# A change to a kernel

A Trainium2 kernel in raw Bass. Each change is traced through the code before it is run; then its result is given, and at the end why.

## The inputs

From the reference program:

~~~python
kernel_name = 'mk_xattn_seq_d4_seqx_r8_a71ed6'
~~~

The reference program's inputs, by name, type and shape:

~~~text
x: float32 [8, 256, 128]
ctx_1024: float32 [8, 256, 128]
mask_1x1xSxS2_ik0: int32 [1, 1, 256, 256]
mask_1x1xSxS2_if1: int32 [1, 1, 256, 256]
L0_xattn_wq_s: float32 [128, 128]
L0_xattn_bq_s: float32 [128]
L0_xattn_wk_s: float32 [128, 128]
L0_xattn_bk_s: float32 [128]
L0_xattn_wv_s: float32 [128, 128]
L0_xattn_bv_s: float32 [128]
L0_xattn_wo_s: float32 [128, 128]
L0_xattn_bo_s: float32 [128]
L0_xattn_wq_c: float32 [128, 128]
L0_xattn_bq_c: float32 [128]
L0_xattn_wk_c: float32 [128, 128]
L0_xattn_bk_c: float32 [128]
L0_xattn_wv_c: float32 [128, 128]
L0_xattn_bv_c: float32 [128]
L0_xattn_wo_c: float32 [128, 128]
L0_xattn_bo_c: float32 [128]
L0_xattn_ff1_w: float32 [128, 512]
L0_xattn_ff1_b: float32 [512]
L0_xattn_ff2_w: float32 [512, 128]
L0_xattn_ff2_b: float32 [128]
L0_xattn_ln1_g: float32 [128]
L0_xattn_ln1_b: float32 [128]
L0_xattn_ln2_g: float32 [128]
L0_xattn_ln2_b: float32 [128]
L0_xattn_ln3_g: float32 [128]
L0_xattn_ln3_b: float32 [128]
L1_xattn_Wq1: float32 [16, 128, 8]
L1_xattn_Wk1: float32 [16, 128, 8]
L1_xattn_Wv1: float32 [16, 128, 8]
L1_xattn_Wq2: float32 [16, 128, 8]
L1_xattn_Wk2: float32 [16, 128, 8]
L1_xattn_Wv2: float32 [16, 128, 8]
L1_xattn_ln1_g: float32 [128]
L1_xattn_ln1_b: float32 [128]
L1_xattn_ln2_g: float32 [128]
L1_xattn_ln2_b: float32 [128]
L1_xattn_ln3_g: float32 [128]
L1_xattn_ln3_b: float32 [128]
L1_xattn_fc1_w: float32 [128, 128]
L1_xattn_fc1_b: float32 [128]
L1_xattn_fc2_w: float32 [128, 128]
L1_xattn_fc2_b: float32 [128]
L2_xattn_e_wq: float32 [128, 128]
L2_xattn_e_wk: float32 [128, 128]
L2_xattn_e_wv: float32 [128, 128]
L2_xattn_e_wm: float32 [128, 128]
L2_xattn_e_w1: float32 [128, 256]
L2_xattn_e_w2: float32 [256, 128]
L2_xattn_e_g1: float32 [128]
L2_xattn_e_b1: float32 [128]
L2_xattn_e_g2: float32 [128]
L2_xattn_e_b2: float32 [128]
L2_xattn_d_wq0: float32 [128, 128]
L2_xattn_d_wk0: float32 [128, 128]
L2_xattn_d_wv0: float32 [128, 128]
L2_xattn_d_wm0: float32 [128, 128]
L2_xattn_d_wq1: float32 [128, 128]
L2_xattn_d_wk1: float32 [128, 128]
L2_xattn_d_wv1: float32 [128, 128]
L2_xattn_d_wm1: float32 [128, 128]
L2_xattn_d_w1: float32 [128, 256]
L2_xattn_d_w2: float32 [256, 128]
L2_xattn_d_g0: float32 [128]
L2_xattn_d_b0: float32 [128]
L2_xattn_d_g1: float32 [128]
L2_xattn_d_b1: float32 [128]
L2_xattn_d_g2: float32 [128]
L2_xattn_d_b2: float32 [128]
L3_xattn_sa_ln_g: float32 [128]
L3_xattn_sa_ln_b: float32 [128]
L3_xattn_sa_in_w: float32 [384, 128]
L3_xattn_sa_in_b: float32 [384]
L3_xattn_sa_out_w: float32 [128, 128]
L3_xattn_sa_out_b: float32 [128]
L3_xattn_ca_q_ln_g: float32 [128]
L3_xattn_ca_q_ln_b: float32 [128]
L3_xattn_ca_kv_ln_g: float32 [128]
L3_xattn_ca_kv_ln_b: float32 [128]
L3_xattn_ca_in_w: float32 [384, 128]
L3_xattn_ca_in_b: float32 [384]
L3_xattn_ca_out_w: float32 [128, 128]
L3_xattn_ca_out_b: float32 [128]
L3_xattn_moe_ln_g: float32 [128]
L3_xattn_moe_ln_b: float32 [128]
L3_xattn_router_w: float32 [8, 128]
L3_xattn_router_b: float32 [8]
L3_xattn_e_fc1_w: float32 [8, 512, 128]
L3_xattn_e_fc1_b: float32 [8, 512]
L3_xattn_e_fc2_w: float32 [8, 128, 512]
L3_xattn_e_fc2_b: float32 [8, 128]
~~~

## The kernel

This version passes the check below. Parts that the changes do not touch are left out, as marked.

~~~python
import concourse.bass as bass
from concourse import mybir
from contextlib import ExitStack
import numpy as np
BATCHES, SEQ, D = 8, 256, 128
HEADS, HD = 16, 8
LHEADS, LHD = 8, 16
EXPERTS, DFF = 8, 512
# ... lines 9 to 15 stand in the diff
LAST_STREAMS = BATCHES // NB - ROUNDS * STREAMS
GROUP = 4
GROUPS = HEADS // GROUP
PV_ROWS = 32
PAIRS = GROUP * NB
P_TILES = 3
TILES = PAIRS // 2
# ... lines 23 to 28 stand in the diff
MATS = [
    [("L0_q", 128), ("L0_k", 128), ("L0_v", 128), ("L0_o", 128), ("L0_cq", 128), ("L0_ck", 128), ("L0_cv", 128),
     ("L0_co", 128), ("L0_f1", 512), ("L0_f2", 512)],
    [("L1_q", 128), ("L1_k", 128), ("L1_v", 128), ("L1_cq", 128), ("L1_ck", 128), ("L1_cv", 128), ("L1_f1", 128),
     ("L1_f2", 128)],
    [("E_q", 128), ("E_k", 128), ("E_v", 128), ("E_m", 128), ("E_f1", 256), ("E_f2", 256),
     ("S_q", 128), ("S_k", 128), ("S_v", 128), ("S_m", 128), ("C_q", 128), ("C_k", 128), ("C_v", 128), ("C_m", 128),
# ... lines 36 to 43 stand in the diff
        ("L3_bq", 1), ("L3_bk", 1), ("L3_bv", 1), ("L3_cbq", 1), ("L3_cbk", 1), ("L3_cbv", 1),
        ("L3_g1", 1), ("L3_b1", 1), ("L3_g2", 1), ("L3_b2", 1), ("L3_gk", 1), ("L3_bkv", 1), ("L3_g3", 1), ("L3_b3", 1),
        ("M_fb1", EXPERTS * DFF // 128)]
# ... lines 47 to 52 left out
LASTS = {
    "load": [("SP", 0.5), ("WAIT", 2.0)], "turn": [("PE", 0.4), ("ACT", 0.5)], "stats": [("DVE", 0.7), ("POOL", 0.9)],
    "normalise": [("DVE", 0.5)], "affine": [("POOL", 1.5)], "plus": [("DVE", 1.2)], "rowmask": [("DVE", 0.7)],
    "qkv": [("PE", 1.4), ("DVE", 1.5), ("DMA", 6.5), ("WAIT", 1.7)], "lengths": [("PE", 0.5), ("DVE", 1.6), ("DMA", 0.6), ("WAIT", 1.7)],
    "maxima": [("PE", 0.45), ("DVE", 1.15)], "neg_split": [("POOL", 0.8)],
    "negatives": [("PE", 0.1), ("ACT", 0.4), ("DMA", 0.6), ("WAIT", 1.7)],
    "exps": [("PE", 0.45), ("ACT", 1.1)], "values": [("PE", 1.05), ("ACT", 0.35)], "out_rows": [("PE", 0.3), ("DVE", 0.4)],
    "out_turn": [("PE", 0.4), ("ACT", 0.5)], "out_product": [("PE", 0.5), ("DVE", 0.8)], "addz": [("DVE", 0.3)],
    "up": [("PE", 1.0), ("ACT", 0.5)], "down": [("PE", 1.0), ("DVE", 0.8)],
    "lin_qkv": [("PE", 1.4), ("DVE", 0.7), ("ACT", 0.6), ("DVE", 0.7)], "lin_kv": [("PE", 0.6), ("DVE", 0.4)],
    "lin_out": [("PE", 0.8), ("DVE", 0.8)], "logits": [("PE", 0.3), ("DVE", 1.0), ("ACT", 0.3)],
# ... lines 64 to 70 stand in the diff
AHEAD = {}
LAG = 30
def hops_of(kind, p):
    hops = LASTS["plus" if kind == "affine" and p["plus"] else kind]
    if kind in ("maxima", "exps") and p["mask"] in (0, 1):
        return [(hops[0][0], 2 * hops[0][1]), *hops[1:]]
    return hops
def lasts(kind, p):
    return sum(t + HOP for _, t in hops_of(kind, p))
def places(entries):
    at, out = 0, {}
    for name, n in entries:
        out[name] = (at, n)
        at += n
    return out, at
MAT_AT, MAT_COLS = places([e for part in MATS for e in part])
PART_ENDS = [sum(n for part in MATS[:i + 1] for _, n in part) for i in range(len(MATS))]
COL_AT, COL_COLS = places(COLS)
ROW_AT, ROW_COLS = places(ROWS)
PART_OF = {name: i for i, part in enumerate(MATS) for name, _ in part}
def uses(kind, p):
    if kind == "turn":
        return {"turned": 1}, [("turned", 1)]
    if kind == "stats":
# ... lines 95 to 142 left out
    if kind == "logits":
        return {"route_read": 1, "gate_diff": 1, "gate_exp": 1}, [("route_read", 1)]
    if kind == "gates":
# ... lines 146 to 151 stand in the diff
        n, w = {}, []
        if p["e"] < EXPERTS:
            n["prob"] = CHUNKS
        if p["e"] >= 1:
            n["expert_mixed"] = 1
            w.append(("expert_mixed", 1))
        return n, w
    if kind == "double":
        return {"doubled": 1}, []
    return {}, []
def stream_steps():
    out = []
    def add(kind, name, needs=None, **p):
        out.append((kind, name, p, needs if needs is not None else [out[-1][1]] if out else []))
    def attention(n, q_from, kv_from, w, bias, mask, lengths, needs, rows=()):
        add("qkv", n, needs, q_from=q_from, kv_from=kv_from, w_names=w, bias=bias, lengths=lengths, mask=mask)
        if lengths:
            add("lengths", f"{n}l")
        before = [f"{n}l"] if lengths else [n]
        for g in range(GROUPS + 4):
            for k in range(TILES):
                if g < GROUPS:
                    add("maxima", f"{n}m{g}/{k}", before, attn=n, g=g, k=k, mask=mask, lengths=lengths)
                    before = [f"{n}m{g}/{k}"]
                    if k == TILES - 2 and g >= 2:
                        before = [*before, f"{n}n{g - 2}"]
                e = g - 2
                if 0 <= e < GROUPS:
                    needs = [f"{n}e{e}/{k - 1}"] if k else [f"{n}n{e}"]
                    former = (e * TILES + k - P_TILES) // TILES
                    if former >= 0:
                        needs.append(f"{n}v{former}")
                    add("exps", f"{n}e{e}/{k}", needs, attn=n, g=e, k=k, mask=mask)
                e = g - 1
                if k == 0 and 0 <= e < GROUPS:
                    add("neg_split", f"{n}s{e}", [f"{n}m{e}/{TILES - 1}"], attn=n, g=e, mask=mask)
                    needs = [f"{n}s{e}"] + [f"{n}e{e - 2}/0"] * (e >= 2) + [f"{n}n{e - 1}"] * (e >= 1)
                    add("negatives", f"{n}n{e}", needs, attn=n, g=e, mask=mask)
            e = g - 4
            if 0 <= e < GROUPS:
                needs = [f"{n}v{e}"] + ([f"{n}r{e - 1}"] if e else list(rows))
                add("out_rows", f"{n}r{e}", needs, attn=n, g=e, mask=mask, lengths=lengths)
            e = g - 3
            if 0 <= e < GROUPS:
                needs = [f"{n}e{e}/{TILES - 1}"] + [f"{n}r{e - 1}"] * (e >= 1) + [f"{n}v{e - 1}"] * (e >= 1)
                add("values", f"{n}v{e}", needs, attn=n, g=e, mask=mask)
    def norm(n, src, needs=None):
        add("stats", f"{n}s", needs, src=src)
        add("normalise", n, src=src)
    def project(n, wo, bv, bo, acc):
        add("out_turn", f"{n}t", [f"a{n[1:]}r{GROUPS - 1}"], bv=bv, of="out_scaled")
# ... lines 203 to 206 left out
    def linear(n, q, kv, w_names, needs, room=(), target=()):
        add("lin_qkv", f"{n}q", needs, q=q, kv=kv, w_names=w_names)
        add("lin_kv", f"{n}k")
        add("lin_out", f"{n}o")
# ... lines 211 to 218 stand in the diff
    add("turn", "h1", src="XH", dst="XT", g=("L0_g1", "L0_b1"), after=("norm", "n0"))
    add("affine", "f0", ["n0"], g="L0_g1", b="L0_b1", dst="X", plus=None)
    attention("a1", "XT", "CT", ("L0_cq", "L0_ck", "L0_cv"), ("L0_cbq", "L0_cbk"), 1, False, ["h1", "c"], ["f0"])
    project("o1", wo="L0_co", bv="L0_cbv", bo="L0_cbo", acc="R")
    norm("n1", "R")
    add("turn", "h2", src="XH", dst="XT", g=("L0_g2", "L0_b2"), after=("norm", "n1"))
    add("affine", "f1", ["n1"], g="L0_g2", b="L0_b2", dst="X", plus=None)
    feed_forward("ff0", "XT", ["h2"], w1="L0_f1", b1="L0_fb1", w2="L0_f2", b2="L0_fb2", chunks=4, mask=None)
    norm("n2", "R", ["ff0", "f1"])
    add("turn", "x1", src="XH", dst="XT", g=("L0_g3", "L0_b3"), after=("norm", "n2"))
    add("affine", "f2", ["n2"], g="L0_g3", b="L0_b3", dst="X", plus=None)
    add("rowmask", "m0", ["f2"], dst="M0", kv=False)
    attention("a2", "XT", "XT", ("L1_q", "L1_k", "L1_v"), (None, None), "causal", True, ["x1"], ["m0"])
    add("addz", "z0", [f"a2r{GROUPS - 1}"])
    norm("n3", "R")
    add("turn", "y1", src="XH", dst="XT", g=("L1_g1", "L1_b1"), after=("norm", "n3"))
    add("affine", "f3", ["n3"], g="L1_g1", b="L1_b1", dst="X", plus=None)
    add("rowmask", "m1", dst="M1", kv=True)
    add("turn", "cm", src="CM", dst="CMT", g=None, after=("rowmask", "m1"))
    attention("a3", "XT", "CMT", ("L1_cq", "L1_ck", "L1_cv"), (None, None), None, True, ["y1", "cm"])
    add("addz", "z1", [f"a3r{GROUPS - 1}"])
    norm("n4", "R")
    add("turn", "y2", src="XH", dst="XT", g=("L1_g2", "L1_b2"), after=("norm", "n4"))
    add("affine", "f4", ["n4"], g="L1_g2", b="L1_b2", dst="X", plus=None)
# ... lines 243 to 247 left out
    linear("le", q="ET", kv="ET", w_names=("E_q", "E_k", "E_v", "E_m"), needs=["e0", "z1"],
           room=["ff1u"], target=["f5"])
# ... lines 250 to 255 left out
    add("affine", "f7", g="E_g2", b="E_b2", dst="CC", plus="CC")
    add("turn", "e2", src="CC", dst="ET", g=None, after=("affine", "f7"))
    linear("ls", q="XT", kv="XT", w_names=("S_q", "S_k", "S_v", "S_m"), needs=["f7", "x2"])
    norm("n8", "R")
    add("affine", "f8", g="D_g0", b="D_b0", dst="X", plus="X")
    add("turn", "d0", src="X", dst="XT", g=None, after=("affine", "f8"))
    linear("lc", q="XT", kv="ET", w_names=("C_q", "C_k", "C_v", "C_m"), needs=["d0", "e2"])
    norm("n9", "R")
    add("affine", "f9", g="D_g1", b="D_b1", dst="X", plus="X")
    add("turn", "d1", src="X", dst="XT", g=None, after=("affine", "f9"))
    feed_forward("ffd", "XT", ["d1"], w1="D_f1", b1=None, w2="D_f2", b2=None, chunks=2, mask=None)
    norm("n10", "R")
    add("affine", "f10", g="D_g2", b="D_b2", dst="X", plus="X")
    norm("n11", "X")
    add("turn", "q3", src="XH", dst="XT", g=("L3_g1", "L3_b1"), after=("norm", "n11"))
    attention("a4", "XT", "XT", ("L3_q", "L3_k", "L3_v"), ("L3_bq", "L3_bk"), None, False, ["q3"])
    norm("n12", "C", ["a4"])
    add("turn", "k3", src="XH", dst="CT", g=("L3_gk", "L3_bkv"), after=("norm", "n12"))
    project("o4", wo="L3_o", bv="L3_bv", bo="L3_bo", acc="X")
    norm("n13", "X", ["o4", "k3"])
    add("turn", "q4", src="XH", dst="XT", g=("L3_g2", "L3_b2"), after=("norm", "n13"))
    attention("a5", "XT", "CT", ("L3_cq", "L3_ck", "L3_cv"), ("L3_cbq", "L3_cbk"), None, False, ["q4", "k3"])
# ... lines 278 to 289 stand in the diff
    def __init__(self, kind, s, name, p, base, end, own, w):
        self.kind, self.s, self.name, self.base, self.end, self.own, self.w = kind, s, name, base, end, own, w
        self.src, self.dst, self.after, self.plus, self.kv = (p.get(n) for n in ("src", "dst", "after", "plus", "kv"))
        self.acc, self.mask, self.b = p.get("acc"), p.get("mask"), p.get("b")
        self.g, self.k = p.get("g"), p.get("k")
        self.attn, self.lengths, self.bias, self.w_names = (p.get(n) for n in ("attn", "lengths", "bias", "w_names"))
# ... lines 296 to 300 left out
def plan(streams):
    entries = stream_steps()
    own_time = {name: lasts(kind, p) for kind, name, p, _ in entries}
    followers = {name: [m for _, m, _, needs in entries if name in needs] for name in own_time}
# ... lines 305 to 309 left out
    done, free, unplaced = {}, {}, [list(entries) for _ in range(streams)]
    banks = {"wide": [0, 0], "maxima": [0, 0], "exps": [0]}
    count, steps, by, released = {}, [], {}, []
    own = [{} for _ in range(streams)]
# ... lines 314 to 320 left out
    while any(unplaced):
        ready = [(s, e) for s in range(streams) for e in unplaced[s] if all((s, n) in done for n in e[3])]
        starts = {(s, e[1]): earliest(s, e[0], e[2], e[3]) for s, e in ready}
        s, (kind, name, p, needs) = min(ready, key=lambda c: (
            starts[c[0], c[1][1]] - URGENCY * (left[c[1][1]] - LAG * c[0]) - AHEAD.get(c[1][0], 0)))
        unplaced[s] = [e for e in unplaced[s] if e[1] != name]
        t, read = starts[s, name], 0
        for engine, duration in hops_of(kind, p):
            if engine != "WAIT":
                t = max(t, free.get(engine, 0))
            t += duration
            if engine != "WAIT":
# ... lines 333 to 340 left out
        elif kind in ("exps", "expert"):
            banks["exps"].append(t - 0.8)
        elif wide:
# ... lines 344 to 347 left out
        st = Step(kind, s, name, p, base, dict(count), dict(own[s]), len(released))
        own[s] |= {what: count[what] for what in n}
        released += [(what, base.get(what, 0) + k) for what, k in wide]
# ... lines 351 to 357 stand in the diff
    x_tok = x.rearrange("n (t p) d -> p n t d", p=128)
    ctx_tok = ctx.rearrange("n (t p) d -> p n t d", p=128)
    out_tok = out.rearrange("n (t p) d -> p n t d", p=128)
    with ExitStack() as stack:
        def sb(name, shape, dt=f32):
            return stack.enter_context(nc.sbuf_tensor(name, shape, dt))
        def psum(name, shape):
            return stack.enter_context(nc.psum_tensor(name, shape, f32))
        def per_stream(name, shape, dt=f32):
            return [sb(f"{name}{s}", shape, dt) for s in range(STREAMS)]
# ... lines 368 to 370 left out
        FC2B = sb("FC2B", [EXPERTS, D])
# ... lines 372 to 376 left out
        expert_no = sb("expert_no", [128, EXPERTS])
# ... lines 378 to 386 left out
        X, C, CC, R, OT = (per_stream(n, [128, TT, D]) for n in ("X", "C", "CC", "R", "OT"))
        XT, CT = per_stream("XT", [128, T]), per_stream("CT", [128, T])
        XH, CM, OF, ET, CMT = R, CC, XT, CT, CT
        BN = per_stream("BN", [128, TT, 6])
        MV = per_stream("MV", [128, TT, 2])
# ... lines 392 to 398 stand in the diff
        QF = per_stream("QF", [128, NB, HEADS])
        LEN, LNAN = per_stream("LEN", [HEADS, NB]), per_stream("LNAN", [HEADS, NB])
        NEG = per_stream("NEG", [128, HEADS * TT])
        HL = per_stream("HL", [128, 2, TT, 2 * GROUP], bf16)
        HF = per_stream("HF", [128, TT, GROUP])
        MT = per_stream("MT", [2 * GROUP, 2, T], bf16)
        P = per_stream("P", [128, P_TILES, 2 * 2 * SEQ])
        OG = per_stream("OG", [128, T])
        RC = per_stream("RC", [128, TT, GROUP])
        LZ = per_stream("LZ", [128, 2, LHEADS])
        LG, MX = per_stream("LG", [128, TT, EXPERTS]), per_stream("MX", [128, TT, 8])
        IX, IXF = per_stream("IX", [128, TT, 8], u32), per_stream("IXF", [128, TT, 2])
        GD, GE, GP, GQ = (per_stream(n, [128, TT]) for n in ("GD", "GE", "GP", "GQ"))
        G, G2 = per_stream("G", [128, TT, EXPERTS]), per_stream("G2", [128, TT, EXPERTS])
        room = [P[s][:, :, :].rearrange("p a k -> p (a k)") for s in range(STREAMS)]
        HB = [r[:, 0:8 * T].rearrange("p (a c t) -> p a c t", a=2, c=4) for r in room]
        LM = [r[:, 4 * T:6 * T].rearrange("p (i t) -> p i t", i=2) for r in room]
        LE = [r[:, 6 * T:8 * T].rearrange("p (i t) -> p i t", i=2) for r in room]
        LQ = [r[:, 8 * T:9 * T] for r in room]
        LK = [r[:, 9 * T:10 * T].rearrange("p (t d) -> p t d", d=D) for r in room]
        LV = [r[:, 10 * T:10 * T + TT * (D + 1)].rearrange("p (t d) -> p t d", d=D + 1) for r in room]
# ... lines 420 to 428 stand in the diff
        ST = [psum(f"ST{i}", [128, 2 * SEQ]) for i in range(2)]
        W = [psum(f"W{i}", [128, 512]) for i in range(2)]
        consts_loaded = nc.alloc_semaphore("consts_loaded")
        pool_consts = nc.alloc_semaphore("pool_consts")
        dve_consts = nc.alloc_semaphore("dve_consts")
        mask_turned = nc.alloc_semaphore("mask_turned")
        mask_copied = nc.alloc_semaphore("mask_copied")
        mats_loaded = [nc.alloc_semaphore(f"mats_loaded{i}") for i in range(len(MATS))]
        sem = {n: nc.alloc_semaphore(n) for n in counted}
        wide_full = nc.alloc_semaphore("wide_full")
        tile_full = nc.alloc_semaphore("tile_full")
# ... lines 440 to 451 stand in the diff
            at, n = MAT_AT[name]
            width = width or n
            return MAT[:, at + chunk * width:at + (chunk + 1) * width]
        def col(name, i=0):
            at = COL_AT[name][0] + i
            return COL[:, at:at + 1]
        def row(name):
            at, n = ROW_AT[name]
            return ROW[:, at:at + n].unsqueeze(1).to_broadcast([128, TT, n])
        def probs(g, pair, first, n):
            at = (pair % 2) * 2 * SEQ + first
            return (g * TILES + pair // 2) % P_TILES, slice(at, at + n)
        def attention_no(st, name):
            return int(name[1:])
        def stack_dmas(st):
            upto = range(attention_no(st, st.attn) + 1)
            return 12 * len(upto) + sum(f"a{n}" in (*WITH_LENGTHS, CLEARS_LENGTHS) for n in upto)
        with nc.Block() as block:
            @block.sync
            def _(sp):
                sp.dma_start(COL[:, :], cols).then_inc(consts_loaded, 16)
                sp.dma_start(mask_in[:, 0, :].rearrange("p (t k) -> p t k", t=QT),
                             mask0.rearrange("(t p) k -> p t k", p=128)).then_inc(consts_loaded, 16)
                sp.dma_start(mask_in[:, 1, :].rearrange("p (t k) -> p t k", t=QT),
                             mask1.rearrange("(t p) k -> p t k", p=128)).then_inc(consts_loaded, 16)
                sp.dma_start(ROW[:, :], rows.partition_broadcast(128)).then_inc(consts_loaded, 16)
                sp.dma_start(FC2B[:, :], fc2_bias).then_inc(consts_loaded, 16)
                for i, end in enumerate(PART_ENDS):
                    at = PART_ENDS[i - 1] if i else 0
                    sp.dma_start(MAT[:, at:end], mats[:, at:end]).then_inc(mats_loaded[i], 16)
                sp.wait_ge(consts_loaded, 80)
            @block.gpsimd
            def _(pool):
                made = [0]
                def link(ins):
                    made[0] += 1
                    ins.then_inc(pool_consts, 1)
                    pool.wait_ge(pool_consts, made[0])
# ... lines 490 to 503 left out
                link(pool.iota(mask_vis[:, 0, 0:EXPERTS].bitcast(i32), pattern=[[1, EXPERTS]], base=0,
# ... lines 505 to 507 left out
                link(pool.tensor_copy(expert_no[:, :], mask_vis[:, 0, 0:EXPERTS].bitcast(i32)))
# ... lines 509 to 511 left out
            def _(dve):
                made = [0]
                def link(ins):
                    made[0] += 1
                    ins.then_inc(dve_consts, 1)
# ... lines 517 to 532 stand in the diff
                dve.wait_ge(consts_loaded, 80)
                dve.tensor_scalar(mask_q[:, :, :, :].rearrange("p m t k -> p m (t k)"), mask_in[:, :, :], 0.0, MASKED,
                                  ALU.is_equal, ALU.mult)
                link(dve.tensor_scalar(mask_vis[:, :, :], mask_in[:, :, :], 0.0, None, ALU.not_equal))
                link(dve.tensor_reduce(mask_any[:, :, :], mask_vis[:, :, :].rearrange("p m (t k) -> p m t k", t=QT),
                                       AX.X, ALU.max))
# ... lines 539 to 549 left out
            def _(pe):
                pe.wait_ge(dve_consts, 100)
                for m in range(2):
                    for kt in range(QT):
                        for qt in range(QT):
                            at = kt * SEQ + qt * 128
                            last = pe.transpose(W[m][:, :].bitcast(bf16)[:, at:at + 128],
                                                mask_q[:, m, qt, kt * 128:(kt + 1) * 128], identb[:, :])
                    last.then_inc(mask_turned, 1)
        def a_round(first_batch, streams):
            steps, by, released, _ = plan(streams)
            with nc.Block() as block:
                @block.sync
                def _(sp):
                    stacks = [0] * STREAMS
                    def load(st):
                        first = first_batch + st.s * NB
                        sp.dma_start(X[st.s][:, :, :].rearrange("p (n t) d -> p n t d", n=NB),
                                     x_tok[:, bass.ds(first, NB), :, :]).then_inc(loaded[st.s], 16)
                        sp.dma_start(C[st.s][:, :, :].rearrange("p (n t) d -> p n t d", n=NB),
# ... lines 570 to 575 stand in the diff
                                (SK, K3, 1, "k_two", (1, 4)), (SK, K3, 2, "k_three", (2,))):
                            sp.wait_ge(sem[what], st.end[what])
                            for r in at:
                                sp.dma_start(stack[s][HD * r:HD * r + HD, :, :], parts[s][:, part, :]) \
                                  .then_inc(stacked[s], 16)
                        if st.name == CLEARS_LENGTHS:
                            sp.dma_start(SK[s][LEN_ROW:LEN_ROW + 1, :, :], no_len[:, :]).then_inc(stacked[s], 16)
# ... lines 583 to 596 stand in the diff
                    def wide(w):
                        if w >= 2:
                            what, value = released[w - 2]
                            pe.wait_ge(sem[what], value)
                        return W[w % 2]
                    def turn(st):
                        s = st.s
                        src = {"X": X, "C": C, "CC": CC, "CM": CM, "XH": XH}[st.src][s]
                        kind = st.after[0]
                        if kind == "load":
                            pe.wait_ge(loaded[s], 32)
                        elif kind == "double":
                            pe.wait_ge(sem["doubled"], st.own["doubled"])
                        elif kind == "pool affine":
                            pe.wait_ge(sem["affined"], st.own["affined"])
                        elif kind == "norm":
                            pe.wait_ge(sem["normed"], st.own["normed"])
                        elif kind == "affine":
# ... lines 615 to 618 left out
                        for t in range(TT):
                            last = pe.transpose(w[:, t * 128:(t + 1) * 128], src[:, t, :], identf[:, :])
                        last.then_inc(wide_full, 1)
                    def qkv(st):
# ... lines 623 to 625 left out
                        pe.wait_ge(mats_loaded[PART_OF[st.w_names[0]]], 16)
# ... lines 627 to 635 left out
                    def lengths(st):
# ... lines 637 to 644 left out
                    def maxima(st):
# ... lines 646 to 650 left out
                        for j in range(2):
                            pair = st.g * PAIRS + 2 * k + j
                            h, b = pair // NB, pair % NB
                            bank = SA[n % 2][:, j * 2 * SEQ:(j + 1) * 2 * SEQ]
                            for qt in range(QT):
# ... lines 656 to 658 left out
                                at = qt * SEQ
# ... lines 660 to 673 left out
                    def exp_scores(st, i):
                        s, g, n = st.s, st.g, st.base.get("prob", 0) + i
                        if n >= 2:
                            pe.wait_ge(sem["prob"], n - 1)
                        pair = g * PAIRS + 2 * st.k + i
                        h, b = pair // NB, pair % NB
                        bank = ST[n % 2]
                        for kt in range(QT):
                            lhs = SK[s][:, h, b * SEQ + kt * 128:b * SEQ + (kt + 1) * 128]
                            first = kt * 128 if st.mask == "causal" else 0
                            at = kt * SEQ
# ... lines 685 to 700 left out
                    def exps(st):
                        s, g = st.s, st.g
                        if st.k == 0:
                            pe.wait_ge(neg_row[s][g % 2], 16 * (attention_no(st, st.attn) * GROUPS // 2 + g // 2 + 1))
                        exp_scores(st, 0)
                        exp_scores(st, 1)
                    def negatives(st):
                        pe.wait_ge(sem["neg_parts"], by[st.s, f"{st.attn}s{st.g}"].end["neg_parts"])
# ... lines 709 to 713 left out
                    def out_rows(st):
                        s, g = st.s, st.g
                        pe.wait_ge(sem["out_copied"], by[s, f"{st.attn}v{g}"].end["out_copied"])
# ... lines 717 to 721 left out
                    def values(st):
                        s, g = st.s, st.g
                        pe.wait_ge(sem["prob"], by[s, f"{st.attn}e{g}/{TILES - 1}"].end["prob"])
# ... lines 725 to 762 left out
                    def up(st):
                        src = {"XT": XT, "ET": ET}[st.x][st.s]
                        pe.wait_ge(sem["turned"], st.own["turned"])
                        pe.wait_ge(mats_loaded[PART_OF[st.w1]], 16)
# ... lines 767 to 772 left out
                    def lin_qkv(st):
# ... lines 774 to 776 left out
                        pe.wait_ge(mats_loaded[PART_OF[st.w_names[0]]], 16)
# ... lines 778 to 791 left out
                    def lin_out(st):
                        s = st.s
                        for b in range(NB):
                            pe.wait_ge(sem["lin_kv"], st.own["lin_kv"] - NB + b + 1)
                            bank = wide(st.w + b)
                            for qt in range(QT):
                                at = (b * QT + qt) * 128
# ... lines 799 to 801 left out
                    def logits(st):
# ... lines 803 to 805 left out
                        for t in range(TT):
                            last = pe.matmul(bank[:, t * EXPERTS:(t + 1) * EXPERTS], XT[s][:, t * 128:(t + 1) * 128],
                                             mat("L3_r"), start=True, stop=True)
                        last.then_inc(wide_full, 1)
                    def gates_turn(st):
# ... lines 811 to 813 left out
                        for t in range(TT):
                            last = pe.transpose(bank[0:EXPERTS, t * 128:(t + 1) * 128], G[s][:, t, :], identf[:, :])
                        last.then_inc(wide_full, 1)
                    def expert_bias(st):
# ... lines 818 to 820 left out
                        for t in range(TT):
                            last = pe.matmul(bank[:, t * 128:(t + 1) * 128], GT[s][:, t * 128:(t + 1) * 128],
                                             FC2B[:, :], start=True, stop=True)
# ... lines 824 to 830 stand in the diff
                        for c in range(CHUNKS):
# ... lines 832 to 845 stand in the diff
                    kinds = {"turn": turn, "qkv": qkv, "lengths": lengths, "maxima": maxima,
                             "negatives": negatives, "exps": exps, "values": values, "out_rows": out_rows,
                             "out_turn": out_turn,
                             "out_product": out_product, "up": up, "down": down, "lin_qkv": lin_qkv, "lin_kv": lin_kv,
                             "lin_out": lin_out, "logits": logits, "gates_turn": gates_turn, "expert_bias": expert_bias,
                             "expert": expert}
                    for st in steps:
                        if st.kind in kinds:
                            kinds[st.kind](st)
                @block.scalar
                def _(act):
# ... lines 857 to 859 left out
                    def turn(st):
                        dst = {"XT": XT, "CT": CT, "CMT": CMT, "ET": ET}[st.dst][st.s]
                        w = wide(st.w)
                        if st.g:
                            act.activation(dst[:, :], w[:, 0:T], ACT.Identity, bias=col(st.g[1]), scale=col(st.g[0])) \
# ... lines 865 to 867 left out
                    def qkv(st):
# ... lines 869 to 875 left out
                    def exps(st):
                        s, g = st.s, st.g
                        for i in range(2):
# ... lines 879 to 881 left out
                            act.activation(P[s][:, *probs(g, 2 * st.k + i, 0, used)], ST[n % 2][:, 0:used], ACT.Exp) \
                               .then_inc(sem["prob"], 1)
                    def negatives(st):
# ... lines 885 to 888 left out
                        act.wait_ge(sem["neg_turned"], st.end["neg_turned"])
                        act.dma_start(SQ[s][MAX_ROW:MAX_ROW + 2, GROUP * g:GROUP * (g + 1), :], MT[s][:, g % 2, :]) \
                           .then_inc(neg_row[s][g % 2], 16)
# ... lines 892 to 900 left out
                    def up(st):
                        for c in range(st.chunks):
                            w = wide(st.w + c)
                            dst = HB[st.s][:, 0, c, :]
                            if st.b1:
                                act.activation(dst, w[:, 0:T], ACT.Relu, bias=col(st.b1, c)).then_inc(sem["hidden"], 1)
# ... lines 907 to 915 left out
                    def logits(st):
                        s = st.s
                        act.wait_ge(sem["gate_diff"], st.end["gate_diff"])
# ... lines 919 to 922 left out
                    def expert(st):
                        if st.e < EXPERTS:
                            for c in range(CHUNKS):
                                n = st.base["prob"] + c
                                act.wait_ge(prob_full, n + 1)
                                act.activation(HB[st.s][:, st.e % 2, c, :], ST[n % 2][:, 0:T], ACT.Gelu,
                                               bias=col("M_fb1", st.e * CHUNKS + c)).then_inc(sem["prob"], 1)
                    kinds = {"turn": turn, "qkv": qkv, "exps": exps, "negatives": negatives, "values": values,
                             "out_turn": out_turn, "up": up,
                             "lin_qkv": lin_qkv, "logits": logits, "gates_turn": gates_turn,
                             "expert": expert}
                    for st in steps:
                        if st.kind in kinds:
                            kinds[st.kind](st)
                @block.gpsimd
                def _(pool):
                    chain = [0]
                    def link(ins):
                        chain[0] += 1
                        ins.then_inc(pool_chain, 1)
                        pool.wait_ge(pool_chain, chain[0])
                    def stats(st):
                        s = st.s
                        pool.wait_ge(sem["variance"], st.end["variance"])
# ... lines 947 to 949 left out
                    def affine(st):
                        if st.plus:
                            return
                        s = st.s
                        pool.wait_ge(sem["normed"], st.own["normed"])
# ... lines 955 to 960 stand in the diff
                        link(pool.tensor_tensor(KR[s][:, :], K32[s][:, :], K3[s][:, 0, :], ALU.subtract))
                        pool.tensor_scalar(K3[s][:, 1, :], KR[s][:, :], 1.0, None, ALU.mult) \
                            .then_inc(sem["k_two"], 1)
                        pool.wait_ge(sem["k_two"], st.end["k_two"])
                        pool.tensor_tensor(K3[s][:, 2, :], KR[s][:, :], K3[s][:, 1, :], ALU.subtract) \
                            .then_inc(sem["k_three"], 1)
                    def neg_split(st):
                        s, g = st.s, st.g
                        pool.wait_ge(sem["stile"], by[s, f"{st.attn}m{g}/{TILES - 1}"].end["stile"])
                        neg = NEG[s][:, g * PAIRS * QT:(g + 1) * PAIRS * QT].rearrange("p (h t) -> p t h", t=TT)
                        src = neg
                        if st.mask in (0, 1):
                            if st.own.get("neg_parts"):
                                pool.wait_ge(sem["neg_parts"], st.own["neg_parts"])
                            src = HF[s][:, :, :]
                            nan = row_nan[:, st.mask, :, :].rearrange("p b t -> p (b t)")
                            link(pool.tensor_tensor(src, neg, nan.unsqueeze(2).to_broadcast([128, TT, GROUP]), ALU.add))
# ... lines 978 to 984 stand in the diff
                @block.vector
                def _(dve):
                    chain = [0]
                    def link(ins):
                        chain[0] += 1
                        ins.then_inc(dve_chain, 1)
                        dve.wait_ge(dve_chain, chain[0])
# ... lines 992 to 1000 left out
                    def double(st):
# ... lines 1002 to 1004 left out
                    def stats(st):
                        s = st.s
                        src = {"R": R, "X": X, "C": C}[st.src][s]
# ... lines 1008 to 1014 left out
                    def normalise(st):
                        s = st.s
                        src = {"R": R, "X": X, "C": C}[st.src][s]
# ... lines 1018 to 1022 left out
                    def affine(st):
# ... lines 1024 to 1033 left out
                    def rowmask(st):
# ... lines 1035 to 1039 left out
                        dve.wait_ge(sem["rowmask"], st.end["rowmask"])
# ... lines 1041 to 1044 left out
                    def qkv(st):
# ... lines 1046 to 1054 left out
                        dve.wait_ge(sem["q_read"], st.end["q_read"])
# ... lines 1056 to 1060 left out
                        dve.tensor_copy(Q3[s][:, 0, :], Q32[s][:, :]).then_inc(sem["q_one"], 1)
                        dve.wait_ge(sem["q_one"], st.end["q_one"])
                        if st.lengths:
                            dve.wait_ge(sem["q_first"], st.end["q_first"])
# ... lines 1065 to 1071 left out
                        dve.wait_ge(sem["k_read"], st.end["k_read"])
                        dve.tensor_copy(K3[s][:, 0, :], K32[s][:, :]).then_inc(sem["k_one"], 1)
                        dve.tensor_copy(Q3[s][:, 1, :], Q32[s][:, :]).then_inc(sem["q_two"], 1)
                        dve.wait_ge(sem["q_two"], st.end["q_two"])
                        dve.tensor_tensor(Q3[s][:, 2, :], Q32[s][:, :], Q3[s][:, 1, :], ALU.subtract) \
                           .then_inc(sem["q_three"], 1)
                    def lengths(st):
# ... lines 1079 to 1082 left out
                        dve.wait_ge(sem["len_read"], st.end["len_read"])
# ... lines 1084 to 1094 left out
                    def maxima(st):
                        s, n = st.s, st.base.get("stile", 0)
                        dve.wait_ge(tile_full, n + 1)
                        at = (st.g * TILES + st.k) * 2 * QT
# ... lines 1099 to 1123 left out
                    def out_product(st):
# ... lines 1125 to 1131 left out
                        dve.wait_ge(sem["out_read"], st.end["out_read"])
# ... lines 1133 to 1139 left out
                    def down(st):
# ... lines 1141 to 1147 left out
                        dve.wait_ge(sem["ff_read"], st.end["ff_read"])
# ... lines 1149 to 1185 left out
                    def logits(st):
# ... lines 1187 to 1189 left out
                        dve.wait_ge(sem["route_read"], st.end["route_read"])
# ... lines 1191 to 1213 left out
                    def expert_bias(st):
                        s = st.s
                        own(st, "gates", "residual")
                        dve.tensor_tensor(X[s][:, :, :], tokens(wide(st.w)), X[s][:, :, :], ALU.add) \
                           .then_inc(sem["expert_mixed"], 1)
                    def expert(st):
# ... lines 1220 to 1228 left out
                        ins.then_inc(sem["expert_mixed"], 1)
                    kinds = {"double": double, "stats": stats, "normalise": normalise, "affine": affine,
# ... lines 1231 to 1250 left out
def _down(w):
    import numpy as np
    return np.transpose(w.reshape(-1, 128, w.shape[1]), (1, 0, 2)).reshape(128, -1)
def kernel(**inputs):
    import numpy as np
    import concourse.bacc as bacc
    from concourse.bass_utils import run_bass_kernel_spmd
    a = {k: np.asarray(v) for k, v in inputs.items()}
    L = [{k[len(f"L{i}_xattn_"):]: v for k, v in a.items() if k.startswith(f"L{i}_xattn_")} for i in range(4)]
    sa, ca = L[3]["sa_in_w"], L[3]["ca_in_w"]
    m = {
        "L0_q": _cols_by_dim(L[0]["wq_s"]), "L0_k": _cols_by_dim(L[0]["wk_s"]), "L0_v": L[0]["wv_s"], "L0_o": L[0]["wo_s"],
# ... lines 1263 to 1265 left out
        "L1_v": np.transpose(L[1]["Wv1"], (1, 0, 2)).reshape(D, D),
        "L1_cq": _by_dim(L[1]["Wq2"]), "L1_ck": _by_dim(L[1]["Wk2"]),
        "L1_cv": np.transpose(L[1]["Wv2"], (1, 0, 2)).reshape(D, D),
# ... lines 1269 to 1272 left out
        "C_q": L[2]["d_wq1"], "C_k": L[2]["d_wk1"], "C_v": L[2]["d_wv1"], "C_m": L[2]["d_wm1"],
        "D_f1": L[2]["d_w1"], "D_f2": _down(L[2]["d_w2"]),
        "L3_q": _cols_by_dim(sa[0:D].T), "L3_k": _cols_by_dim(sa[D:2 * D].T), "L3_v": sa[2 * D:].T,
# ... lines 1276 to 1281 stand in the diff
    sb_, cb_ = L[3]["sa_in_b"], L[3]["ca_in_b"]
    c = {
        "L0_bq": _cols_by_dim(L[0]["bq_s"]), "L0_bk": _cols_by_dim(L[0]["bk_s"]), "L0_bv": L[0]["bv_s"],
# ... lines 1285 to 1290 left out
        "M_fb1": L[3]["e_fc1_b"].reshape(-1),
# ... lines 1292 to 1294 left out
    for i in (0, 1):
        for n in (1, 2, 3):
            for kind in "gb":
                c[f"L{i}_{kind}{n}"] = r[f"L{i}_{kind}{n}"] = L[i][f"ln{n}_{kind}"]
    for kind in "gb":
        for n in (1, 2):
            r[f"E_{kind}{n}"] = L[2][f"e_{kind}{n}"]
        for n in (0, 1, 2):
            r[f"D_{kind}{n}"] = L[2][f"d_{kind}{n}"]
    arrays = {
# ... lines 1305 to 1310 stand in the diff
    }
    arrays = {k: np.ascontiguousarray(v) for k, v in arrays.items()}
    nc = bacc.Bacc("TRN2", target_bir_lowering=False, num_devices=1)
    args = [nc.dram_tensor(f"in_{k}", v.shape, mybir.dt.from_np(v.dtype), kind="ExternalInput").ap()
            for k, v in arrays.items()]
    out = nc.dram_tensor("out", (BATCHES, SEQ, D), mybir.dt.float32, kind="ExternalOutput").ap()
    build(nc, *args, out)
    got = run_bass_kernel_spmd(nc, [{f"in_{k}": v for k, v in arrays.items()}], core_ids=[0])
    return got.results[0]["out"]
~~~

## The check

Each version is built for the chip and then run in the instruction-level simulator with its race detector on. The run must end, and the outputs must be finite and agree with the reference within bounds. A version can fail by a data race, a semaphore race, a deadlock, NaN or inf, wrong values, a read of memory that it has not written, or a refusal by the build. The simulator fills memory that was never written with NaN and refuses most reads of bytes that still belong to an earlier tile. The race detector takes semaphore waits and drains, with what follows from them, as order. Queue order serves between TensorE's matmuls and transposes, except in the row-tile case below; on another engine it does not order a compute instruction's write after an earlier compute instruction's read, whatever the distance. It also counts as data races, when nothing orders them, two engines on one PSUM bank and 32-partition quadrant, reads included; two matmuls from different row tiles of one tiling mode into one bank and quadrant; and two Pool instructions in which different Q7 cores both read or both write the same 16 partitions, the cores being counted from each operand's start partition. A wait on an engine's compute instruction covers its earlier compute instructions. Most reads of SBUF or PSUM bytes last written under another tensor's name are refused, padding included.

## Change 1, to the kernel above

~~~diff
--- before.py
+++ after.py
@@ -9,7 +9,7 @@
 CHUNKS = DFF // 128
 QT = SEQ // 128
 NB = 1
-STREAMS = 3
+STREAMS = 4
 T = NB * SEQ
 TT = NB * QT
 ROUNDS = BATCHES // (NB * STREAMS)
@@ -23,6 +23,7 @@
 EPS = 1e-5
 MASKED = -1e30
 HUGE = 3e38
+TWO_ONES = float(np.array([0x3F803F80], np.uint32).view(np.float32)[0])
 ATTN_SCALE = 1.0 / float(np.sqrt(HD))
 SPLIT_ROWS, LEN_ROW, MAX_ROW = 48, 64, 96
 WITH_LENGTHS, CLEARS_LENGTHS = ("a2", "a3"), "a4"
@@ -36,8 +37,8 @@
      ("D_f1", 256), ("D_f2", 256)],
     [("L3_q", 128), ("L3_k", 128), ("L3_v", 128), ("L3_o", 128), ("L3_cq", 128), ("L3_ck", 128), ("L3_cv", 128),
      ("L3_co", 128), ("L3_r", 8)],
-    [("M_f1", EXPERTS * DFF), ("M_f2", EXPERTS * DFF)],
 ]
+EXPERT_MATS = ("M_f1", "M_f2")
 COLS = [("L0_bq", 1), ("L0_bk", 1), ("L0_bv", 1), ("L0_cbq", 1), ("L0_cbk", 1), ("L0_cbv", 1), ("L0_fb1", 4),
         ("L0_g1", 1), ("L0_b1", 1), ("L0_g2", 1), ("L0_b2", 1), ("L0_g3", 1), ("L0_b3", 1),
         ("L1_g1", 1), ("L1_b1", 1), ("L1_g2", 1), ("L1_b2", 1), ("L1_g3", 1), ("L1_b3", 1), ("L1_fb1", 1),
@@ -64,7 +65,7 @@
     "gates": [("DVE", 1.2)],
     "gates_turn": [("PE", 0.3), ("ACT", 0.5)], "expert_bias": [("PE", 0.5), ("DVE", 0.4)],
     "expert": [("PE", 3.6), ("DVE", 0.5)], "store": [],
-    "double": [("DVE", 0.4)],
+    "double": [("DVE", 0.4)], "restore": [("POOL", 3.0)], "fetch": [("WAIT", 3.0)],
 }
 HOP = 0.15
 URGENCY = 0.003
@@ -146,6 +147,8 @@
         return {"gates": 1}, []
     if kind == "gates_turn":
         return {"gates_turned": 1}, [("gates_turned", 1)]
+    if kind == "restore":
+        return {"restored": 1}, []
     if kind == "expert_bias":
         return {"expert_mixed": 1}, [("expert_mixed", 1)]
     if kind == "expert":
@@ -211,8 +214,9 @@
         add("out_turn", f"{n}t", [f"{n}o", *room], bv=None, of="lin_out")
         add("out_product", n, [f"{n}t", *target], wo=w_names[3], bo=None, acc=None)
     add("load", "load")
-    add("turn", "x", src="X", dst="XT", g=None, after=("load",))
-    attention("a0", "XT", "XT", ("L0_q", "L0_k", "L0_v"), ("L0_bq", "L0_bk"), 0, False, ["x"])
+    add("restore", "clean", ["load"])
+    add("turn", "x", ["load"], src="X", dst="XT", g=None, after=("load",))
+    attention("a0", "XT", "XT", ("L0_q", "L0_k", "L0_v"), ("L0_bq", "L0_bk"), 0, False, ["x", "clean"])
     add("turn", "c", ["x"], src="C", dst="CT", g=None, after=("load",))
     project("o0", wo="L0_o", bv="L0_bv", bo="L0_bo", acc="R")
     norm("n0", "R")
@@ -278,12 +282,16 @@
     project("o5", wo="L3_co", bv="L3_cbv", bo="L3_cbo", acc="X")
     norm("n14", "X")
     add("turn", "h3", src="XH", dst="XT", g=("L3_g3", "L3_b3"), after=("norm", "n14"))
-    add("logits", "r")
+    add("fetch", "fetch0", [f"a5e{GROUPS - 1}/{TILES - 1}"], e=0)
+    add("fetch", "fetch1", ["fetch0"], e=1)
+    add("logits", "r", ["h3"])
     add("gates", "g")
     add("gates_turn", "gt")
     add("expert_bias", "bias")
     for e in range(EXPERTS + 1):
-        add("expert", f"mix{e}", e=e)
+        if e >= 2:
+            add("fetch", f"fetch{e}", [f"mix{e - 2}"], e=e)
+        add("expert", f"mix{e}", [f"mix{e - 1}" if e else "bias", f"fetch{e}"], e=e)
     add("store", "store")
     return out
 class Step:
@@ -351,7 +359,7 @@
         steps.append(st)
         by[s, name] = st
     return steps, by, released, sorted(count)
-def build(nc, x, ctx, mask0, mask1, mats, cols, rows, fc2_bias, out):
+def build(nc, x, ctx, mask0, mask1, mats, expert_mats, cols, rows, fc2_bias, out):
     f32, bf16, i32, u32 = mybir.dt.float32, mybir.dt.bfloat16, mybir.dt.int32, mybir.dt.uint32
     ALU, ACT, AX = mybir.AluOpType, mybir.ActivationFunctionType, mybir.AxisListType
     counted = plan(1)[3]
@@ -392,7 +400,6 @@
         RS = per_stream("RS", [128, TT])
         AM = per_stream("AM", [128, TT])
         M0, M1 = per_stream("M0", [128, TT]), per_stream("M1", [128, TT])
-        Q3, K3 = per_stream("Q3", [128, 3, T], bf16), per_stream("K3", [128, 3, T], bf16)
         SQ, SK = per_stream("SQ", [128, HEADS, T], bf16), per_stream("SK", [128, HEADS, T], bf16)
         V_COLS = HEADS * (HD + 1)
         V = per_stream("V", [128, TT, V_COLS + PV_ROWS])
@@ -420,9 +427,13 @@
         KVB = [r[:, 12 * T - NB * (D + LHEADS):12 * T].rearrange("p (b d) -> p b d", b=NB) for r in room]
         GT = [r[0:EXPERTS, 8 * T:9 * T] for r in room]
         Q32, K32 = [r[:, T:2 * T] for r in room], [r[:, 2 * T:3 * T] for r in room]
+        Q3, K3 = ([r[:, at:at + 3 * T // 2].bitcast(bf16).rearrange("p (i t) -> p i t", i=3) for r in room]
+                  for at in (5 * T, 13 * T // 2))
         KR = [r[:, 4 * T:5 * T] for r in room]
         LB = [r[0:HEADS, 3 * T:4 * T].bitcast(bf16)[:, 0:T] for r in room]
         NZ = [r[0:HEADS, 0:T].rearrange("p (b k) -> p b k", b=NB) for r in room]
+        expert_room = [SQ[s][:, :, :].rearrange("p h t -> p (h t)").bitcast(f32)[:, 0:4 * DFF].rearrange(
+            "p (m e k) -> p m e k", m=2, e=2) for s in range(STREAMS)]
         mask_in = room[0][:, 0:2 * QT * SEQ].rearrange("p (m k) -> p m k", m=2).bitcast(i32)
         mask_vis = room[0][:, 2 * QT * SEQ:4 * QT * SEQ].rearrange("p (m k) -> p m k", m=2)
         SA = [psum(f"SA{i}", [128, 4 * SEQ]) for i in range(2)]
@@ -440,12 +451,13 @@
         prob_full = nc.alloc_semaphore("prob_full")
         dve_chain = nc.alloc_semaphore("dve_chain")
         pool_chain = nc.alloc_semaphore("pool_chain")
+        fetched = [[nc.alloc_semaphore(f"fetched{s}_{i}") for i in range(2)] for s in range(STREAMS)]
         loaded = [nc.alloc_semaphore(f"loaded{s}") for s in range(STREAMS)]
         stacked = [nc.alloc_semaphore(f"stacked{s}") for s in range(STREAMS)]
         neg_row = [[nc.alloc_semaphore(f"neg_row{s}_{i}") for i in range(2)] for s in range(STREAMS)]
         stored = nc.alloc_semaphore("stored")
         of_round = [*sem.values(), wide_full, tile_full, prob_full, dve_chain, pool_chain, *loaded, *stacked,
-                    *(h for pair in neg_row for h in pair), stored]
+                    *(h for pair in (*neg_row, *fetched) for h in pair), stored]
         numbers = [h.num for h in of_round]
         assert sorted(numbers) == list(range(min(numbers), max(numbers) + 1))
         def mat(name, chunk=0, width=None):
@@ -517,16 +529,13 @@
                     dve.wait_ge(dve_consts, made[0])
                 def pairs(ap):
                     return ap.rearrange("p h t -> p (h t)").bitcast(f32)
-                two_ones = float(np.array([0x3F803F80], np.uint32).view(np.float32)[0])
                 for s in range(STREAMS):
-                    dve.memset(pairs(SQ[s][:, :, :]), 0.0)
                     dve.memset(pairs(SK[s][:, :, :]), 0.0)
                     dve.memset(V[s][:, :, :], 0.0)
                 dve.memset(no_len[:, :], 0.0)
                 link(dve.memset(minus_half[:, :], -0.5))
                 for s in range(STREAMS):
-                    dve.memset(pairs(SQ[s][LEN_ROW:LEN_ROW + 1, :, :]), two_ones)
-                    dve.memset(pairs(SK[s][MAX_ROW:MAX_ROW + 2, :, :]), two_ones)
+                    dve.memset(pairs(SK[s][MAX_ROW:MAX_ROW + 2, :, :]), TWO_ONES)
                     dve.memset(V[s][:, :, 0:V_COLS].rearrange("p t (h d) -> p t h d", d=HD + 1)[:, :, :, HD:HD + 1], 1.0)
                 dve.wait_ge(pool_consts, 100)
                 dve.tensor_reduce(head_mask[:, :], identf[:, :].rearrange("p (d h) -> p h d", h=HEADS), AX.X, ALU.add)
@@ -570,6 +579,8 @@
                                      ctx_tok[:, bass.ds(first, NB), :, :]).then_inc(loaded[st.s], 16)
                     def qkv(st):
                         s = st.s
+                        if st.name == "a0":
+                            sp.wait_ge(sem["restored"], st.own["restored"])
                         for stack, parts, part, what, at in (
                                 (SQ, Q3, 0, "q_one", (0, 1, 2)), (SK, K3, 0, "k_one", (0, 3, 5)),
                                 (SQ, Q3, 1, "q_two", (3, 4)), (SQ, Q3, 2, "q_three", (5,)),
@@ -583,14 +594,26 @@
                     def lengths(st):
                         sp.wait_ge(sem["len_row"], st.end["len_row"])
                         sp.dma_start(SK[st.s][LEN_ROW:LEN_ROW + 1, :, :], LB[st.s][:, :]).then_inc(stacked[st.s], 16)
+                    def fetch(st):
+                        s, e = st.s, st.e
+                        if e < 2:
+                            sp.wait_ge(sem["prob"], by[s, f"a5e{GROUPS - 1}/{TILES - 1}"].end["prob"])
+                        elif e == 2:
+                            sp.wait_ge(sem["prob"], by[s, "mix0"].end["prob"])
+                        else:
+                            sp.wait_ge(sem["expert_mixed"], by[s, f"mix{e - 2}"].end["expert_mixed"])
+                        for m, n in ((0, e), (1, e - 1)):
+                            if 0 <= n < EXPERTS:
+                                sp.dma_start(expert_room[s][:, m, n % 2, :], expert_mats[:, m, n, :]) \
+                                  .then_inc(fetched[s][e % 2], 16)
                     def store(st):
                         sp.wait_ge(sem["expert_mixed"], st.own["expert_mixed"])
                         first = first_batch + st.s * NB
                         sp.dma_start(out_tok[:, bass.ds(first, NB), :, :],
                                      X[st.s][:, :, :].rearrange("p (n t) d -> p n t d", n=NB)).then_inc(stored, 16)
                     for st in steps:
-                        if st.kind in ("load", "qkv", "lengths", "store"):
-                            {"load": load, "qkv": qkv, "lengths": lengths, "store": store}[st.kind](st)
+                        if st.kind in ("load", "qkv", "lengths", "fetch", "store"):
+                            {"load": load, "qkv": qkv, "lengths": lengths, "fetch": fetch, "store": store}[st.kind](st)
                     sp.wait_ge(stored, 16 * streams)
                 @block.tensor
                 def _(pe):
@@ -824,7 +847,7 @@
                         last.then_inc(wide_full, 1)
                     def expert(st):
                         s, w, e = st.s, st.w, st.e
-                        pe.wait_ge(mats_loaded[PART_OF["M_f1"]], 16)
+                        pe.wait_ge(fetched[s][e % 2], 16 * sum((n < EXPERTS) + (n >= 1) for n in range(e % 2, e + 1, 2)))
                         if e >= 1:
                             pe.wait_ge(sem["prob"], st.own["prob"])
                             bank = wide(w)
@@ -832,14 +855,14 @@
                             if e < EXPERTS:
                                 n = st.base["prob"] + c
                                 pe.wait_ge(sem["prob"], n - 1)
-                                pe.matmul(ST[n % 2][:, 0:T], mat("M_f1", e * CHUNKS + c, 128), XT[s][:, :],
+                                pe.matmul(ST[n % 2][:, 0:T], expert_room[s][:, 0, e % 2, c * 128:(c + 1) * 128], XT[s][:, :],
                                           start=True, stop=True).then_inc(prob_full, 1)
                             if e >= 1:
                                 for i in range(c * TT, (c + 1) * TT):
                                     t, d = i // CHUNKS, i % CHUNKS
                                     last = pe.matmul(bank[:, t * 128:(t + 1) * 128],
                                                      HB[s][:, (e - 1) % 2, d, t * 128:(t + 1) * 128],
-                                                     mat("M_f2", (e - 1) * CHUNKS + d, 128),
+                                                     expert_room[s][:, 1, (e - 1) % 2, d * 128:(d + 1) * 128],
                                                      start=(d == 0), stop=(d == CHUNKS - 1), skip_group_check=True)
                         if e >= 1:
                             last.then_inc(wide_full, 1)
@@ -955,6 +978,10 @@
                         link(pool.tensor_tensor(X[s][:, :, :], XH[s][:, :, :], row(st.g), ALU.mult))
                         pool.tensor_tensor(X[s][:, :, :], X[s][:, :, :], row(st.b), ALU.add) \
                             .then_inc(sem["affined"], 1)
+                    def restore(st):
+                        rows = SQ[st.s][:, :, :].rearrange("p h t -> p (h t)").bitcast(f32)
+                        link(pool.memset(rows, 0.0))
+                        pool.memset(rows[LEN_ROW:LEN_ROW + 1, :], TWO_ONES).then_inc(sem["restored"], 1)
                     def qkv(st):
                         s = st.s
                         pool.wait_ge(sem["k_one"], st.end["k_one"])
@@ -978,7 +1005,7 @@
                         high, low = HL[s][:, g % 2, :, 0:GROUP], HL[s][:, g % 2, :, GROUP:2 * GROUP]
                         link(pool.tensor_scalar(high, src, 1.0, None, ALU.mult))
                         pool.tensor_tensor(low, src, high, ALU.subtract).then_inc(sem["neg_parts"], 1)
-                    kinds = {"stats": stats, "affine": affine, "qkv": qkv, "neg_split": neg_split}
+                    kinds = {"stats": stats, "affine": affine, "restore": restore, "qkv": qkv, "neg_split": neg_split}
                     for st in steps:
                         if st.kind in kinds:
                             kinds[st.kind](st)
@@ -1276,6 +1303,8 @@
         "L3_o": L[3]["sa_out_w"].T,
         "L3_cq": _cols_by_dim(ca[0:D].T), "L3_ck": _cols_by_dim(ca[D:2 * D].T), "L3_cv": ca[2 * D:].T,
         "L3_co": L[3]["ca_out_w"].T, "L3_r": L[3]["router_w"].T,
+    }
+    experts = {
         "M_f1": np.transpose(L[3]["e_fc1_w"], (2, 0, 1)).reshape(D, -1),
         "M_f2": np.transpose(L[3]["e_fc2_w"].reshape(EXPERTS, D, DFF // 128, 128), (3, 0, 2, 1)).reshape(128, -1),
     }
@@ -1305,6 +1334,7 @@
         "x": a["x"], "ctx": a["ctx_1024"],
         "mask0": a["mask_1x1xSxS2_ik0"].reshape(SEQ, SEQ), "mask1": a["mask_1x1xSxS2_if1"].reshape(SEQ, SEQ),
         "mats": np.concatenate([m[n] for n in MAT_AT], axis=1),
+        "expert_mats": np.stack([experts[n].reshape(128, EXPERTS, DFF) for n in EXPERT_MATS], axis=1),
         "cols": np.concatenate([c[n].reshape(-1, 128) for n in COL_AT], axis=0).T,
         "rows": np.concatenate([r[n] for n in ROW_AT]),
         "fc2_bias": L[3]["e_fc2_b"],
~~~

### Trace

1. Hunks in order.
- `STREAMS` 3→4: `ROUNDS` = 2, `LAST_STREAMS` = 0, one more copy of each per-stream buffer and semaphore.
- `TWO_ONES` becomes global.
- `M_f1`/`M_f2` leave `MAT`; `mats_loaded` goes from 5 to 4.
- `LASTS` and `uses` gain `restore`, `fetch` and the semaphore `restored`.
- Step `clean` comes after `load`; `a0` needs it.
- Steps `fetch0`..`fetch8`; `mix{e}` needs `fetch{e}`.
- `build` takes `expert_mats`.
- `Q3`/`K3` become views of `P` at f32 columns 1280..1664 and 1664..2048; `expert_room` is a view of `SQ`.
- Semaphores `fetched[s][0..1]` join `of_round`.
- The setup memsets of `SQ` are removed.
- SP: a `restored` wait and the `fetch` DMAs.
- PE `expert`: new wait, operands from `expert_room`.
- Pool: `restore`.
- Host: `expert_mats`, shape [128, 2, 8, 512].

2. Does SBUF grow? Bytes per partition for one stream: X, C, CC, R, OT 5120; XT, CT 2048; SQ, SK 16384; V 2·176·4 = 1408; MT 1024; P 12288; OG 1024; small tiles 856. The fourth stream adds 40152. `MAT` feeds matmuls beside the f32 `XT`, so 8192 columns free 32768 bytes, and `Q3`/`K3` free 3·3072 = 9216. The printed tensors shrink by 1832 bytes net. Lines 368 to 386 are partly left out.

3. `LAST_STREAMS` = 8 − 2·4 = 0. The calls of `a_round` are in lines 1231 to 1250, left out. Two rounds of four cover batches 0..7.

4. Semaphore numbering. `fetched` is allocated between `pool_chain` and `loaded` and is listed in `of_round`, so the contiguity assert holds. `restored` enters through `counted`. Thirteen semaphores are added, out of the 256 on the core, of which some are reserved.

5. Who writes `SQ` before its first read? `link(pool.memset(rows, 0.0))` covers 128 partitions × 2048 f32, all 8192 bytes, under the name `SQ`. Then row 64 gets `TWO_ONES`, two bf16 ones per word, as the removed DVE memset did. Both operands are SBUF, legal for Pool. Counted from the start partition, partition 64 is written by core 4 and then by core 0. The Trainium skill ("GPSIMD Engine Reference") warns that consecutive Pool instructions are no barrier between cores; the `pool_chain` wait inside `link` stands between these two. Neighbouring Pool instructions touch other tensors or another stream's `SQ`. No wait went away with the removed memsets: `link(dve.memset(minus_half...))` stays.

6. Do the stack DMAs follow the restore? The qkv step of the first attention has name `a0`, and SP runs `wait_ge(sem["restored"], st.own["restored"])` before its DMAs into `SQ`. `a0` needs `clean`, so `own` holds the key. Only Pool increments `restored`, to 1..4 in step order. In round 2, `restore` overwrites expert weights that PE read in round 1; the round ends on `stored` ≥ 64, which follows every `expert_mixed`, and the block boundary follows (reset lines left out). Rows 48..63 and 65..127 are zero again and row 64 is ones.

7. Do `Q3`/`K3` overlap another view that is live during qkv? NZ is 0..256, Q32 256..512, K32 512..768, LB 768..896, KR 1024..1280. Q3 starts at 1280 and K3 ends at 2048, each 384 f32 = 768 bf16 = 3·T. All disjoint. They lie in probability tile 1 (1024..2048), as KR already did.

8. Write after read on tile 1. Earlier readers include PE `values`, `LM`/`LE` users and `HB[:, 1]`. DVE writes `Q3` after `q_read`, downstream of this step's projection matmuls, which stand later on PE than the previous attention's `values`; `a4` is chained behind `lc`, `ffd` and `n11`. `HB[:, 1]` belongs to the previous round. In the other direction, ACT `exps` first writes tile 1 at g = 0, k = 1. Every Pool or DVE reader of `Q3`/`K3` increments `k_two`, `k_three` or `q_three`, which SP waits on before the DMAs counted in `stack_dmas`. PE must wait on `stacked` before reading `SQ`/`SK`; that line is left out, and the same count covers all twelve DMAs.

9. First fetch over `SQ`. `fetch0` and `fetch1` wait on `prob` at the end of `a5e3/1`. That step needs `e3/0` (hence `n3`, `m3/1`) and `v2` (former = (6+1−3)//2 = 2), which needs `e2/1` and `v1`, and so on down. It is therefore the stream's last PE reader of `SQ`, and the ACT exp consumes its scores. The `negatives` DMAs into rows 96..97 were each awaited by `pe.wait_ge(neg_row...)` at k = 0. No access to `SQ` from `a5` remains open.

10. Slots by hand, as (m, slot).
- fetch0: f1[0]→(0,0). `mix0` waits `fetched[0]` ≥ 16.
- fetch1: f1[1]→(0,1), f2[0]→(1,0). `mix1` waits `fetched[1]` ≥ 32 and reads exactly these.
- fetch2: f1[2]→(0,0), f2[1]→(1,1). It waits on `prob` at the end of `mix0`; the fourth Gelu waited `prob_full` for the last reader of (0,0). Slot (1,1) has had no expert reader, and SP has already passed the `a5` wait. `mix2` waits 48.
- fetch3: (0,1) and (1,0), both read in `mix1`; it waits on `expert_mixed` at the end of `mix1`. `mix3` waits 64.
- fetch5: (0,1) and (1,0), read in `mix3`; `mix5` waits 96.
- fetch8: only f2[7]→(1,1), last read in `mix6`; `mix8` waits 16·(1+2+2+2+1) = 128.
The DVE `expert` reads the bank that `last.then_inc(wide_full, 1)` announces; that `last` is the step's final matmul, so it covers the f1 matmuls too. The DVE body is left out.

11. Can different increments meet a `fetched` wait? The Trainium skill ("DMA: Bandwidth & Descriptors") warns about several DMAs in flight on one semaphore. Each wait here asks for the full total issued so far, and fetch e+2 is issued only after results of `mix{e}`, which come after PE passed its wait. Every fetch DMA is awaited before the round ends.

12. Deadlock? All engines walk the one list `steps`. `fetch0` needs `a5e3/1`, `fetch1` needs `fetch0`, `fetch{e}` needs `mix{e-2}`, so each SP wait names an earlier step and `by[...]` finds it. `r` now names `h3`, its former default; `store` still defaults to `mix8`.

13. Values. The old column (e·4 + c)·128 of `M_f1` equals `[:, 0, e, c·128]` after `reshape(128, 8, 512)`; the same holds for `M_f2` with e−1 and d. `expert_room` is 2·2·512 = 2048 f32, the full row of `SQ`. Source and destination are both [128, 512], and the argument order matches `arrays`. The dropped `mats_loaded[4]` wait goes with its DMA.

14. Forecast. No printed line leads to a fault. The riskiest new access is the fetch DMA overwriting a weight slot that PE read two steps earlier, closed by `sp.wait_ge(sem["expert_mixed"], by[s, f"mix{e - 2}"].end["expert_mixed"])` and, for e = 2, by the `prob` wait. The remaining uncertainty lies in left-out lines: the empty last round and the exact space total. A pass is expected.

Verdict before the run: it passes the check (chance of passing: 80 in 100).

### Result

The version failed with a data race.

~~~text
RaceCondition: Serialization hazard (Pool instruction with Q7 core 0 writing SBUF partitions 64-79 then Pool instruction with Q7 core 4 writing SBUF partitions 64-79): the earlier instruction is Pool instruction #25 and engine Pool is only synchronized with Pool instructions through #24 when the current instruction issues; two Q7 cores both reading, or both writing, the same 16 SBUF partitions at the same time can corrupt data and hang the Pool engine (seen on trn2 hardware). Make the Pool engine wait for the earlier instruction's completion before it issues the current one.
Earlier instruction:
I-9251 :  PL Memset wait:S[pool_chain]>=1 out=[dt.float32@SQ0_set+131072:[[2048, 1], [1, 2048]]] mode=Const constant=1065369472  update:S[restored]++1
Current instruction:
I-9252 :  PL Memset out=[dt.float32@SQ1_set:[[2048, 128], [1, 2048]]] mode=Const constant=0  update:S[pool_chain]++1
~~~

## Trying a fix

The message names Pool instruction #25, the memset of one row of `SQ0`: offset 131072 is 64 × 2048, so it starts at partition 64. Q7 cores are counted from the operand's start partition, so core 0 writes there. The next Pool instruction is the first memset of `restore` for stream 1, on `SQ1` from partition 0, where core 4 serves partitions 64 to 79. The hazard concerns partitions, whatever the tensor, so step 5's remark about another stream's `SQ` does not excuse it. The change's `link` orders #24 before #25, but #25 only increments `restored`, and Pool never waits on it. Pool must wait for that completion before whichever Pool instruction follows. A wait at the end of `restore` covers every follower, in both rounds. No other printed Pool write starts above partition 0.

~~~diff
--- before.py
+++ after.py
@@ -983,4 +983,5 @@
                         link(pool.memset(rows, 0.0))
                         pool.memset(rows[LEN_ROW:LEN_ROW + 1, :], TWO_ONES).then_inc(sem["restored"], 1)
+                        pool.wait_ge(sem["restored"], st.end["restored"])
                     def qkv(st):
                         s = st.s
~~~

`st.end["restored"]` counts this step's own increment, and only Pool raises `restored`, so the wait ends once the row memset completes and cannot deadlock. The next memset then starts with core 0 idle. No semaphore, buffer or step is added, and the values stay the same. The remaining risk is a second fault behind the first, in the `fetch` transfers, the views of `Q3` and `K3`, or the left-out lines; the printed waits appear to cover the new accesses. Chance of passing: 84 in 100.

The patched version passed the check.

The pass confirms the cause: with the wait, Pool holds the next instruction until the one-row memset has completed. This is real ordering and cures the fault; the patched version was not run on a chip. All of the change is kept. It gives up only the overlap of that memset with the Pool instruction behind it. The printed lines show no other place to mend.

## Why change 1 failed

The deciding rule comes from the check: two Pool instructions in which different Q7 cores both write the same 16 partitions need a wait or an explicit drain between them, even on different tensors. The Trainium skill ("GPSIMD Engine Reference") states that consecutive Pool instructions are no barrier between cores. Before the change these memsets ran on DVE, where the rule does not apply. The message reports corruption and hangs on trn2; this kernel was not run on a chip.

The trace in hindsight. Step 5 reached the spot and closed it wrongly. It counted correctly that partition 64 is written "by core 4 and then by core 0" and that `link` separates the two memsets of one `restore`. It then dismissed the next pair: "Neighbouring Pool instructions touch other tensors or another stream's `SQ`." That assumed the hazard needs the same tensor. The check's rule speaks of "the same 16 partitions" and different cores, not of bytes or names.

Step 14's "No printed line leads to a fault." is therefore false, and it named the wrong riskiest access: the fault lies in the printed `restore`, not in left-out lines. Steps 10 and 11 recount correctly, and the patched version keeps those lines. Step 8's "Every Pool or DVE reader of `Q3`/`K3` increments `k_two`, `k_three` or `q_three`" is too wide: the Pool subtract into `KR` reads `K3[s][:, 0, :]` and increments `pool_chain`. The wait in its `link` places it before `k_two`, so the ordering that step 8 argues for stands for this reader; some of the DVE lines of `qkv` are left out.

To carry over. When a change adds or moves a Pool instruction, compare the start partitions of its operands with those of the Pool instructions before and after it, on any tensor: if a different core, counted from the start partition, also writes (or also reads) the same 16 partitions, the check requires order between them: a Pool wait that covers the earlier one's completion, or a drain.
